# A change to a kernel

A Trainium2 kernel in Tile for eight cores. Each change is traced through the code before it is run; then its result is given, and at the end why.

## The inputs

From the reference program:

~~~python
kernel_name = 'mk_adj_ffn_d1_adj_256_592363'
~~~

The reference program's inputs, by name, type and shape, before any split over the cores:

~~~text
x: bfloat16 [2708, 256]
adj: bfloat16 [2708, 2708]
L0_gnn_gat_W: bfloat16 [3, 256, 256]
L0_gnn_gat_a: bfloat16 [3, 512, 1]
L0_gnn_edge_Wih: bfloat16 [768, 256]
L0_gnn_edge_Whh: bfloat16 [768, 256]
L0_gnn_edge_bih: bfloat16 [768]
L0_gnn_edge_bhh: bfloat16 [768]
L0_gnn_node_Wih: bfloat16 [768, 256]
L0_gnn_node_Whh: bfloat16 [768, 256]
L0_gnn_node_bih: bfloat16 [768]
L0_gnn_node_bhh: bfloat16 [768]
L0_ffn_Wr: bfloat16 [256, 8]
L0_ffn_br: bfloat16 [8]
L0_ffn_W1: bfloat16 [8, 256, 512]
L0_ffn_b1: bfloat16 [8, 512]
L0_ffn_W2: bfloat16 [8, 512, 256]
L0_ffn_b2: bfloat16 [8, 256]
L0_ffn_gamma: bfloat16 [256]
L0_ffn_beta: bfloat16 [256]
~~~

## The kernel

This version passes the check below.

~~~python
import contextlib
import ml_dtypes
import numpy as np
import concourse.bass as bass
from concourse import mybir
from concourse.alu_op_type import AluOpType as OP
from concourse.masks import make_identity
from concourse.mybir import ActivationFunctionType as AF
N, H, NH, F, E = 2708, 256, 3, 512, 8
R = 340
NB = 22
RT = [(0, 128), (128, 128), (256, 84)]
BIG = 1e30
GROUP = [list(range(8))]
f32, bf = mybir.dt.float32, mybir.dt.bfloat16
UNITS = [(t, i, 128, [(i, 128 * t, 0, 128)]) for t in range(2) for i in range(NH)]
UNITS += [(2, 3, 126, [(0, 256, 0, 84), (1, 256, 84, 42)]), (3, 4, 126, [(1, 298, 0, 42), (2, 256, 42, 84)])]
def cb(b):
    return 128 * b if b < 21 else N - 128
def input_shard_spec():
    return {}
def _consts():
    c = np.zeros((128, 5 * 128 + 168), np.float32)
    for u in UNITS:
        for i, r0, p0, n in u[3]:
            for row in (i, 6 + i):
                c[row, 128 * u[1] + p0 : 128 * u[1] + p0 + n] = 1.0
    for k, u in enumerate(UNITS[6:]):
        pat = c[:, 640 + 84 * k : 724 + 84 * k]
        pat[:] = 1.0
        for i, r0, p0, n in u[3]:
            for j in range(n):
                pat[p0 + j, r0 - 256 + j] = 0.0
    d = np.zeros((128, 128 + 7), np.float32)
    d[:, 0:128] = np.eye(128)
    for g in range(4):
        for i in range(3):
            for l in range(2):
                d[32 * g + 3 * l + i, 128 + i] = -1.0
                d[32 * g + 6 + 3 * l + i, 128 + 3 + i] = -1.0
        d[32 * g + 12, 128 + 6] = 1.0
    return c.astype(ml_dtypes.bfloat16), d
def kernel(tc, ins, outs):
    nc = tc.nc
    V, S, G, T, Y = nc.vector, nc.scalar, nc.gpsimd, nc.tensor, nc.sync
    x, adj, out = ins["x"], ins["adj"], outs[0]
    AXX = mybir.AxisListType.X
    pid = nc.partition_id()
    last = pid // 7
    def within(e, lo, hi):
        return nc.s_assert_within(e, lo, hi, skip_runtime_bounds_check_because="pid is below 8")
    start = [within(pid * R + 128 * t - last * 12, 0, N - RT[t][1]) for t in range(3)]
    start42 = within(pid * R + 298 - last * 12, 0, N - 42)
    lnst = [within(pid * 384 + 128 * t - last * (2688 + 128 * t - 2580), 0, N - 128) for t in range(3)]
    shift = within(12 - last * 12, 0, 12)
    cblob_d, cblobf_d = (nc.inline_tensor(c, name=f"cblob{k}") for k, c in enumerate(_consts()))
    with (
        contextlib.ExitStack() as stack,
        tc.sbuf_pool(name="w", bufs=1) as w,
        tc.sbuf_pool(name="ov", bufs=1) as ov,
        tc.sbuf_pool(name="tmp", bufs=2) as tmp,
        tc.psum_pool(name="ps", bufs=4) as ps,
        tc.psum_pool(name="pg", bufs=2) as pg,
        tc.psum_pool(name="pa", bufs=1) as pa,
    ):
        def bank(name, dt=f32):
            return ps.tile([128, 512 if dt == f32 else 1024], dt, name=name, tag="sc")
        ENG = mybir.EngineType
        stack.enter_context(tc.manual_schedule(engines={ENG.PE, ENG.Activation, ENG.DVE, ENG.Pool, ENG.SP}))
        X6 = w.tile([128, 6, H], bf, name="X6")
        G.memset(X6[:, 5, :], 0.0)
        gw = w.tile([128, NH, 2, H], bf, name="gw")
        S.dma_start(out=gw[:], in_=ins["L0_gnn_gat_W"][:, :, :].rearrange("i (h p) g -> p i h g", p=128))
        aq = w.tile([12, 128], bf, name="aq")
        S.dma_start(out=aq[:], in_=ins["L0_gnn_gat_a"][:, :, :].rearrange("i (q p) o -> (i q) (p o)", p=128))
        for t in range(3):
            Y.dma_start(out=X6[:, t, :], in_=x[bass.ds(lnst[t], 128), :])
        A_r = [w.tile([128, N], bf, name=f"A_r{t}") for t in range(3)]
        for t, (o, n) in enumerate(RT):
            Y.dma_start(out=A_r[t][0:n, :], in_=adj[bass.ds(start[t], n), :])
        cbl = w.tile([128, 808], bf, name="cbl")
        cblf = w.tile([128, 135], f32, name="cblf")
        Y.dma_start(out=cblf[:], in_=cblobf_d[:, :])
        Y.dma_start(out=cbl[:], in_=cblob_d[:, :])
        identf, comb = cblf[:, 0:128], cblf[:, 128:135]
        gsh = w.tile([96, 4, H], bf, name="gsh")
        for k, nm in enumerate(["edge_Wih", "edge_Whh", "node_Wih", "node_Whh"]):
            for g in range(3):
                Y.dma_start(out=gsh[32 * g : 32 * g + 32, k], in_=ins["L0_gnn_" + nm][bass.ds(within(pid * 32 + 256 * g, 0, 736), 32), :])
        for t, (o, n) in enumerate(RT):
            Y.dma_start(out=X6[0:n, 3 + t, :], in_=x[bass.ds(start[t], n), :])
        brow = w.tile([128, 2, 2, 512], bf, name="brow")
        G.memset(brow[:], 0.0)
        for k, g_ in enumerate(["edge", "node"]):
            bih, bhh = ins[f"L0_gnn_{g_}_bih"], ins[f"L0_gnn_{g_}_bhh"]
            for j, b_ in enumerate((bih, bhh)):
                Y.dma_start(out=brow[j : j + 1, k, 0, :], in_=b_[0:512].unsqueeze(0))
                Y.dma_start(out=brow[j : j + 1, k, 1, 256 * j : 256 * j + 256], in_=b_[512:768].unsqueeze(0))
        ident = w.tile([128, 128], bf, name="ident")
        make_identity(nc, ident[:])
        ones = w.tile([128, 128], bf, name="ones")
        G.memset(ones[:], 1.0)
        nhalf = w.tile([128, 4], f32, name="nhalf")
        G.memset(nhalf[:], -0.5)
        onef = w.tile([128, 128], f32, name="onef")
        G.memset(onef[:], 1.0)
        noti = w.tile([128, 128], bf, name="noti")
        V.tensor_scalar(out=noti[:], in0=ident[:], scalar1=-1.0, scalar2=1.0, op0=OP.mult, op1=OP.add)
        warm = w.tile([128, 1], f32, name="warm")
        S.activation(out=warm[:], in_=ones[:, 0:1], func=AF.Exp)
        zp = pg.tile([128, 512], f32, name="zp", tag="g")
        V.memset(zp[:], 0.0)
        esend = w.tile([12, 176 + 12 + R], f32, name="esend")
        vown = w.tile([128, 3, 26], bf, name="vown")
        dcol = w.tile([128, 3], f32, name="dcol")
        G.memset(vown[:, :, 12:13], 0.0)
        G.memset(vown[:, :, 25:26], 1.0)
        G.memset(dcol[:], 0.0)
        G.memset(esend[:], 0.0)
        mv = w.tile([128, 6, 2], f32, name="mv")
        rstd = w.tile([128, 6], f32, name="rstd")
        hh = w.tile([128, 6, H], bf, name="hh")
        def rsqrt(dst, src, p, k):
            G.tensor_scalar(out=dst, in0=src, scalar1=1e-5, scalar2=None, op0=OP.add)
            G.tensor_tensor(out=dst, in0=dst, in1=nhalf[0:p, 0:k], op=OP.pow)
        def layer_stats(src, mvs, rs, k):
            st6 = tmp.tile([128, k, 6], f32, name=f"st{k}")
            for t in range(k):
                V.bn_stats(out=st6[:, t], in_=src[:, t])
            for t in range(k):
                V.bn_aggr(out=mvs[:, t], in_=st6[:, t])
            rsqrt(rs, mvs[:, :, 1], 128, k)
        def norm_rows(t):
            V.tensor_scalar(out=hh[:, t], in0=X6[:, t], scalar1=mv[:, t, 0:1], scalar2=rstd[:, t : t + 1], op0=OP.subtract, op1=OP.mult)
        def stream(dst, k):
            for _ in range(k):
                T.matmul(dst[:], lhsT=ones[:], rhs=ones[:, 0:1].broadcast_to([128, 512]), start=True, stop=True)
        def gather(dst, src, pat):
            with tc.collective(replica_groups=GROUP, shared_outs=[dst], sems=1) as cc:
                inc = cc.remote_dma_broadcast_einops(dst, src, remote_sem=cc.sems[0], repeat=pat)
                cc.wait_inc(cc.sems[0], 16, acquire=[dst])
        A_T = w.tile([128, NB, R], bf, name="A_T")
        P_T = ov.tile([128, NB, R], bf, name="P_T", offset=0)
        M_T = ov.tile([128, NB, R], bf, name="M_T", offset=14976)
        dup = 128 - (N - 21 * 128)
        CH = ((0, 8), (8, 8), (16, 6))
        dj = w.tile([128, 128], bf, name="dj")
        def adj_diag(t):
            o, n = RT[t]
            dia = A_r[t][0:n, bass.ds(start[t], n)]
            V.tensor_tensor_reduce(out=dj[0:n, 0:n], in0=dia, in1=ident[0:n, 0:n], scale=1.0, scalar=0.0, op0=OP.mult, op1=OP.add, accum_out=dcol[0:n, t : t + 1])
            V.tensor_tensor(out=dia, in0=dia, in1=noti[0:n, 0:n], op=OP.mult)
        def adj_T(t, c):
            o, n = RT[t]
            b0, nb = CH[c]
            tp = bank("tpa", bf)
            tp3 = tp[:].rearrange("p (b c) -> p b c", b=8)
            for b in range(b0, b0 + nb):
                T.transpose(tp3[:, b - b0, 0:n], A_r[t][0:n, cb(b) : cb(b) + 128], ident[0:n, 0:n])
            dst = A_T[:, b0 : b0 + nb, o : o + n]
            (V.tensor_copy if c == 2 and t else S.copy)(dst, tp3[:, 0:nb, 0:n])
            if c == 2:
                G.memset(A_T[0:dup, 21, o : o + n], 0.0)
        def adj_masks(t, c, m_eng):
            o, n = RT[t]
            b0, nb = CH[c]
            src = A_T[:, b0 : b0 + nb, o : o + n]
            V.tensor_scalar(out=P_T[:, b0 : b0 + nb, o : o + n], in0=src, scalar1=0.0, scalar2=None, op0=OP.is_gt)
            m_eng.tensor_scalar(out=M_T[:, b0 : b0 + nb, o : o + n], in0=src, scalar1=0.0, scalar2=None, op0=OP.is_lt)
        def logits(cols, blocks=range(NB)):
            for m, Z_T in enumerate((P_T, M_T)):
                for b in blocks:
                    j = b % 4
                    T.matmul(zp[32 * j : 32 * j + 13, cols], lhsT=vb[:, b, 13 * m : 13 * m + 13], rhs=Z_T[:, b, cols], start=(m == 0 and b < 4), stop=(m == 1 and b + 4 >= NB), tile_position=(0, 32 * j))
        vall = w.tile([128, 8, 3, 26], bf, name="vall")
        hall = w.tile([128, 8, 3, H], bf, name="hall", tag="hall")
        vb = vall[:].rearrange("p s t k -> p (s t) k")
        hb = hall[:].rearrange("p s t k -> p (s t) k")
        L = ov.tile([12, 8, 182 + R], f32, name="L", offset=91264)
        if True:
            layer_stats(X6[:, 0:3], mv[:, 0:3], rstd[:, 0:3], 3)
            aqp = bank("aqp", bf)
            T.transpose(aqp[:, 0:12], aq[:], ident[0:12, 0:12])
            WT = ov.tile([128, NH, 2, 2, 128], bf, name="WT", offset=42240)
            wt_flat = WT[:].rearrange("p i a b c -> p (i a b c)")
            tpw = [bank(f"tpw{k}", bf) for k in range(2)]
            k = 0
            for i in range(NH):
                for a_ in range(2):
                    for b_ in range(2):
                        T.transpose(tpw[k // 6][:, 128 * (k % 6) : 128 * (k % 6) + 128], gw[:, i, b_, 128 * a_ : 128 * a_ + 128], ident[:])
                        k += 1
            aT = w.tile([128, 12], bf, name="aT")
            V.tensor_copy(aT[:], aqp[:, 0:12])
            S.copy(wt_flat[:, 0:768], tpw[0][:, 0:768])
            S.copy(wt_flat[:, 768:1536], tpw[1][:, 0:768])
            xtp = bank("xtp", bf)
            for t in range(3):
                for b_ in range(2):
                    T.transpose(xtp[:, 128 * (2 * t + b_) : 128 * (2 * t + b_) + 128], X6[:, t, 128 * b_ : 128 * b_ + 128], ident[:])
            xT = w.tile([128, 6, 128], bf, name="xT")
            S.copy(xT[:], xtp[:, 0:768].rearrange("p (k c) -> p k c", k=6))
            wap = bank("wap")
            for b_ in range(2):
                for i in range(NH):
                    for a_ in range(2):
                        T.matmul(wap[:, 6 * b_ + i : 6 * b_ + i + 4 : 3], lhsT=WT[:, i, a_, b_], rhs=aT[:, 4 * i + a_ : 4 * i + a_ + 3 : 2], start=(a_ == 0), stop=(a_ == 1))
            wahl = w.tile([128, 2, 12], bf, name="wahl")
            wap3 = wap[:, 0:12].rearrange("p (b k) -> p b k", b=2)
            V.tensor_copy(wahl[:, :, 0:6], wap3)
            V.tensor_tensor(out=wahl[:, :, 6:12], in0=wap3, in1=wahl[:, :, 0:6], op=OP.subtract)
            adj_diag(0)
            vp = bank("vp")
            for t in range(3):
                for b_ in range(2):
                    T.matmul(vp[:, 12 * t : 12 * t + 12], lhsT=xT[:, 2 * t + b_], rhs=wahl[:, b_], start=(b_ == 0), stop=(b_ == 1))
            for b_ in range(2):
                T.matmul(vp[:, 36:48], lhsT=ones[:], rhs=wahl[:, b_], start=(b_ == 0), stop=(b_ == 1))
            vp4 = vp[:, 0:48].rearrange("p (t h k) -> p t h k", t=4, h=2)
            vhi = w.tile([128, 4, 6], f32, name="vhi")
            V.tensor_copy(vhi[:], vp4[:, :, 0])
            vs4 = w.tile([128, 4, 6], f32, name="vs4")
            V.tensor_tensor(out=vs4[:], in0=vp4[:, :, 1], in1=vhi[:], op=OP.add)
            vf = w.tile([128, 3, 6], f32, name="vf")
            V.tensor_tensor(out=vf[:], in0=mv[:, 0:3, 0:1].broadcast_to([128, 3, 6]), in1=vs4[:, 3:4].broadcast_to([128, 3, 6]), op=OP.mult)
            V.tensor_tensor(out=vf[:], in0=vs4[:, 0:3], in1=vf[:], op=OP.subtract)
            V.tensor_tensor(out=vf[:], in0=vf[:], in1=rstd[:, 0:3].unsqueeze(2).broadcast_to([128, 3, 6]), op=OP.mult)
            vfp = vf[:].rearrange("p t (s i) -> p t s i", s=2)
            vo = vown[:, :, 0:12].rearrange("p t (s l i) -> p t s l i", s=2, l=2)
            V.tensor_copy(vo[:, :, :, 0], vfp)
            V.tensor_tensor(out=vo[:, :, :, 1], in0=vfp, in1=vo[:, :, :, 0], op=OP.subtract)
            V.tensor_copy(vown[:, :, 13:19], vown[:, :, 6:12])
            V.tensor_copy(vown[:, :, 19:25], vown[:, :, 0:6])
            hflat = hall[:].rearrange("p s t k -> p s (t k)")
            vflat = vall[:].rearrange("p s t k -> p s (t k)")
            adj_T(0, 0)
            adj_T(0, 1)
            adj_T(0, 2)
            for t in range(3):
                norm_rows(t)
            adj_diag(1)
            with tc.collective(replica_groups=GROUP, shared_outs=[vflat, hflat], sems=2) as cc:
                cc.remote_dma_broadcast_einops(vflat, vown[:].rearrange("p t k -> p (t k)"), remote_sem=cc.sems[0], repeat="R p f -> S p R f")
                cc.remote_dma_broadcast_einops(hflat, hh[:, 0:3].rearrange("p t k -> p (t k)"), remote_sem=cc.sems[1], repeat="R p f -> S p R f")
                cc.wait_inc(cc.sems[0], 16, acquire=[vflat])
                for c in range(3):
                    adj_masks(0, c, V)
                for c in range(3):
                    adj_T(1, c)
                adj_diag(2)
                for c in range(3):
                    adj_masks(1, c, V)
                for c in range(3):
                    adj_T(2, c)
                logits(slice(0, 256))
                for c in range(3):
                    adj_masks(2, c, V)
                logits(slice(256, R))
                cc.wait_inc(cc.sems[1], 16, acquire=[hflat])
            zs = w.tile([128, R], f32, name="zs")
            V.tensor_copy(zs[:], zp[:, 0:R])
            ez = bank("ez")
            ez3 = ez[:, 0:21].rearrange("p (t k) -> p t k", t=3)
            V.memset(ez[:, 14:21], 0.0)
            for t, (o, n) in enumerate(RT):
                T.matmul(ez3[0:n, t], lhsT=zs[:, o : o + n], rhs=comb, start=True, stop=True)
            nef = w.tile([128, 3, 6], f32, name="nef")
            z7 = w.tile([128, 3, 7], f32, name="z7")
            V.tensor_copy(z7[:], ez3)
            z6 = z7[:, :, 0:6]
            V.scalar_tensor_tensor(out=nef[:], in0=z6, scalar=0.2, in1=z6, op0=OP.mult, op1=OP.min)
            ehl = w.tile([128, 3, 2, 6], bf, name="ehl")
            V.tensor_copy(ehl[:, :, 0], nef[:])
            V.tensor_tensor(out=ehl[:, :, 1], in0=nef[:], in1=ehl[:, :, 0], op=OP.subtract)
            etp, etf = bank("etp", bf), bank("etf")
            for t in range(3):
                T.transpose(etf[0:6, 128 * t : 128 * t + 128], nef[:, t], identf)
            for t in range(3):
                T.transpose(etp[0:12, 128 * t : 128 * t + 128], ehl[:, t].rearrange("p l i -> p (l i)"), ident[:])
            esf, esb = esend[0:6, 176:], esend[:, 0:176].bitcast(bf)
            V.tensor_copy(esf[:, bass.ds(shift, R)], etf[0:6, 0:R])
            V.tensor_copy(esb[:, bass.ds(shift, R)], etp[0:12, 0:R])
            gather(L[:], esend[:, 6:], "R p f -> S p R f")
            cnt = bank("cnt")
            T.matmul(cnt[0:1, 0:3], lhsT=onef[:, 0:1], rhs=z7[:, :, 6], start=True, stop=True)
            cnts = w.tile([1, 2], f32, name="cnts")
            V.tensor_reduce(out=cnts[:, 0:1], in_=cnt[0:1, 0:3], axis=AXX, op=OP.add)
            negs = w.tile([1, 1], mybir.dt.int32, name="negs")
            V.tensor_scalar(out=negs[:], in0=cnts[:, 0:1], scalar1=1.0, scalar2=None, op0=OP.min)
        gT = ov.tile([128, 8, 4, 2, 3, 32], bf, name="gT", offset=78976)
        gTo = w.tile([128, 4, 2, 3, 32], bf, name="gTo")
        tpg = bank("tpg", bf)
        for k in range(4):
            for b_ in range(2):
                T.transpose(tpg[:, 96 * (2 * k + b_) : 96 * (2 * k + b_) + 96], gsh[:, k, 128 * b_ : 128 * b_ + 128], ident[0:96, 0:96])
        S.copy(gTo[:].rearrange("p k b g f -> p (k b g f)"), tpg[:, 0:768])
        gather(gT[:].rearrange("p s k b g f -> p s (k b g f)"), gTo[:].rearrange("p k b g f -> p (k b g f)"), "R p f -> S p R f")
        def gTv(k, b_, g0, g1):
            return gT[:, :, k, b_, g0:g1].rearrange("p s g f -> p g s f")
        hT = w.tile([128, 2, 3, 128], bf, name="hT")
        nsT = w.tile([128, 2, R], bf, name="nsT")
        nsp = {}
        def neighbour_sum(b_, blocks):
            if b_ not in nsp:
                nsp[b_] = pa.tile([128, 512], f32, name=f"nsp{b_}", tag=["rz", "nn"][b_])
            for b in blocks:
                T.matmul(nsp[b_][:, 0:R], lhsT=hb[:, b, 128 * b_ : 128 * b_ + 128], rhs=A_T[:, b], start=(b == 0), stop=(b == NB - 1))
        def neighbour_copy(b_):
            S.copy(nsT[:, b_], nsp[b_][:, 0:R])
        def score_bias(t):
            V.tensor_scalar(out=A_r[t][:], in0=A_r[t][:], scalar1=0.0, scalar2=BIG, op0=OP.is_le, op1=OP.mult)
        score_bias(0)
        Lf = L[0:6, :, 182:]
        ebs = [ov.tile([128, 8 * R], f32, name=f"eb{k}", offset=46336 + 10880 * k) for k in range(3)]
        Ld = tc.dram_tile([6, 8 * R], f32, name="Ld")
        Y.dma_start(out=Ld[:, :].rearrange("i (s c) -> i s c", s=8), in_=Lf)
        def e_load(s, dst):
            for i, r0, p0, m in next(u for u in UNITS if u[1] == s)[3]:
                Y.dma_start(out=dst[p0 : p0 + m], in_=Ld[i, :].partition_broadcast(m))
        def e_broadcast(s, dst, on_dve):
            for k in range(8):
                eb = bank("eb")
                T.matmul(eb[:, 0:R], lhsT=cbl[0:12, 128 * s : 128 * s + 128], rhs=L[:, k, 0 : R // 2].bitcast(bf), start=True, stop=True)
                (V.tensor_copy if k in on_dve else S.copy)(dst[:, R * k : R * k + R], eb[:, 0:R])
        e_load(2, ebs[2])
        W1 = []
        W2 = [None, None]
        def load_W1():
            W1.append(ov.tile([128, E, 2, F], bf, name="W1", offset=29952))
            for b_ in range(2):
                Y.dma_start(out=W1[0][:, :, b_], in_=ins["L0_ffn_W1"][:, 128 * b_ : 128 * b_ + 128].rearrange("e p f -> p e f"))
        def load_W2(j):
            W2[j] = ov.tile([128, E, 2, H], bf, name=f"W2{j}", offset=[68096, 0][j])
            for q in range(2):
                Y.dma_start(out=W2[j][:, :, q], in_=ins["L0_ffn_W2"][:, 256 * j + 128 * q : 256 * j + 128 * q + 128].rearrange("e p d -> p e d"))
        Y.dma_start(out=A_r[2][84:126, :], in_=adj[bass.ds(start[2], 42), :])
        b1q = w.tile([32, 128], bf, name="b1q")
        Y.dma_start(out=b1q[:], in_=ins["L0_ffn_b1"][:, :].rearrange("e (q p) -> (e q) p", p=128))
        Wrb = w.tile([128, 2, E], bf, name="Wrb")
        Y.dma_start(out=Wrb[:], in_=ins["L0_ffn_Wr"][:, :].rearrange("(h p) e -> p h e", p=128))
        brb = w.tile([128, E], bf, name="brb")
        Y.dma_start(out=brb[:], in_=ins["L0_ffn_br"][:].partition_broadcast(128))
        gbb = w.tile([128, 2, H], bf, name="gbb")
        Y.dma_start(out=gbb[:, 0], in_=ins["L0_ffn_gamma"][:].partition_broadcast(128))
        Y.dma_start(out=gbb[:, 1], in_=ins["L0_ffn_beta"][:].partition_broadcast(128))
        rm_d = np.zeros((8, 128, 3), ml_dtypes.bfloat16)
        for r in range(8):
            for t, (o, n) in enumerate(RT):
                for p in range(n):
                    rm_d[r, p, t] = 0.0 if (r == 7 and o + p < 12) else 1.0
        rmt = nc.inline_tensor(rm_d, name="rowmask")
        rmf = w.tile([128, 3], bf, name="rmf")
        Y.dma_start(out=rmf[:], in_=rmt[bass.ds(pid, 1), :, :].squeeze(0))
        xe = w.tile([128, 3, H], f32, name="xe")
        x2 = ov.tile([128, 3, H], f32, name="x2", offset=96896)
        def gru_gates_h(k, t):
            o, n = RT[t]
            rz = pa.tile([128, 512], f32, name="rz", tag="rz")
            nn = pa.tile([128, 512], f32, name="nn", tag="nn")
            T.matmul(rz[0:n], lhsT=ones[:, 0:n], rhs=brow[:, k, 0], start=True, stop=False)
            T.matmul(nn[0:n], lhsT=ones[:, 0:n], rhs=brow[:, k, 1], start=True, stop=False)
            for b_ in range(2):
                T.matmul(rz[0:n], lhsT=hT[:, b_, t, 0:n], rhs=gTv(2 * k + 1, b_, 0, 2), start=False, stop=False)
                T.matmul(nn[0:n, 256:512], lhsT=hT[:, b_, t, 0:n], rhs=gTv(2 * k + 1, b_, 2, 3), start=False, stop=False)
            return rz, nn
        def gru_gates_x(k, t, inT, rz, nn):
            o, n = RT[t]
            for b_ in range(2):
                T.matmul(rz[0:n], lhsT=inT[:, b_, o : o + n], rhs=gTv(2 * k, b_, 0, 2), start=False, stop=(b_ == 1))
            for b_ in range(2):
                T.matmul(nn[0:n, 0:256], lhsT=inT[:, b_, o : o + n], rhs=gTv(2 * k, b_, 2, 3), start=False, stop=(b_ == 1))
        def gru_rz(k, t, rz):
            n = RT[t][1]
            th = tmp.tile([128, 512], bf, name="th")
            S.activation(out=th[0:n], in_=rz[0:n], func=AF.Tanh, scale=0.5)
            return th
        def gru_pre(k, t, th, nn, z=True):
            n = RT[t][1]
            u = tmp.tile([128, H], f32, name="u")
            V.scalar_tensor_tensor(out=u[0:n], in0=th[0:n, 0:256], scalar=1.0, in1=nn[0:n, 256:512], op0=OP.add, op1=OP.mult)
            V.scalar_tensor_tensor(out=u[0:n], in0=u[0:n], scalar=0.5, in1=nn[0:n, 0:256], op0=OP.mult, op1=OP.add)
            if z:
                V.tensor_scalar(out=th[0:n, 256:512], in0=th[0:n, 256:512], scalar1=0.5, scalar2=0.5, op0=OP.mult, op1=OP.add)
            return u
        def gru_n(k, t, u):
            n = RT[t][1]
            nt = tmp.tile([128, H], bf, name="nt")
            S.activation(out=nt[0:n], in_=u[0:n], func=AF.Tanh)
            return nt
        def gru_mix(k, t, th, nt, eng):
            n = RT[t][1]
            dd = tmp.tile([128, H], bf, name="dd")
            eng.tensor_tensor(out=dd[0:n], in0=hh[0:n, 3 + t], in1=nt[0:n], op=OP.subtract)
            eng.tensor_tensor(out=dd[0:n], in0=dd[0:n], in1=th[0:n, 256:512], op=OP.mult)
            eng.tensor_tensor(out=dd[0:n], in0=dd[0:n], in1=nt[0:n], op=OP.add)
            return dd
        def gru_out(k, t, dd):
            n = RT[t][1]
            dst, base = ((xe, X6[0:n, 3 + t]), (x2, xe[0:n, t]))[k]
            V.scalar_tensor_tensor(out=dst[0:n, t], in0=dd[0:n], scalar=dcol[0:n, t : t + 1], in1=base, op0=OP.mult, op1=OP.add)
        class Cell:
            def __init__(self, k, t):
                self.k, self.t = k, t
            def gates_h(self):
                self.rz, self.nn = gru_gates_h(self.k, self.t)
            def gates_x(self):
                gru_gates_x(self.k, self.t, (nsT, esT)[self.k], self.rz, self.nn)
            def gates(self):
                self.gates_h()
                self.gates_x()
            def a1(self):
                self.th = gru_rz(self.k, self.t, self.rz)
            def d1(self):
                self.u = gru_pre(self.k, self.t, self.th, self.nn)
            def a2(self):
                self.nt = gru_n(self.k, self.t, self.u)
            def mix(self, eng=G):
                self.dd = gru_mix(self.k, self.t, self.th, self.nt, eng)
            def d2(self):
                gru_out(self.k, self.t, self.dd)
        mv2 = w.tile([128, 3, 2], f32, name="mv2")
        rs2 = w.tile([128, 3], f32, name="rs2")
        tf = xe
        tb = ov.tile([128, 3, H], bf, name="tb", offset=99968)
        tT = ov.tile([128, 2, 3, 128], bf, name="tT", offset=101504)
        tlo = ov.tile([128, 3, H], bf, name="tlo", offset=53504)
        def norm_stats(t):
            layer_stats(x2[:, t : t + 1], mv2[:, t : t + 1], rs2[:, t : t + 1], 1)
        def norm_apply(t, eng=G):
            V.tensor_scalar(out=tb[:, t], in0=x2[:, t], scalar1=mv2[:, t, 0:1], scalar2=rs2[:, t : t + 1], op0=OP.subtract, op1=OP.mult)
            eng.tensor_scalar(out=tf[:, t], in0=x2[:, t], scalar1=mv2[:, t, 0:1], scalar2=rs2[:, t : t + 1], op0=OP.subtract, op1=OP.mult)
            G.tensor_tensor(out=tlo[:, t], in0=tf[:, t], in1=tb[:, t], op=OP.subtract)
        def norm_T(t):
            tp = bank("tpt", bf)
            for b_ in range(2):
                T.transpose(tp[:, 128 * b_ : 128 * b_ + 128], tb[:, t, 128 * b_ : 128 * b_ + 128], ident[:])
            S.copy(tT[:, :, t], tp[:, 0:256].rearrange("p (a c) -> p a c", a=2))
        GT = ov.tile([128, NH, 2, R], bf, name="GT", offset=104416)
        esT = ov.tile([128, 2, R], bf, name="esT", offset=103040)
        den = w.tile([128, 8], f32, name="den")
        iden = w.tile([128, 8], f32, name="iden")
        mcol = w.tile([128, 8], f32, name="mcol")
        scs = [ov.tile([128, N], f32, name=f"sc{k}", offset=10848 * k) for k in range(2)]
        Bts = [ov.tile([128, NB, 128], bf, name="Bt0", offset=21696), ov.tile([128, NB, 128], bf, name="Bt1", offset=91264)]
        ecs = [ov.tile([128, 6, 128], bf, name="ec0", offset=27328), w.tile([128, 6, 128], bf, name="ec1")]
        def ttr(u, eb, k):
            at, s, n, parts = UNITS[u]
            V.tensor_tensor_reduce(out=scs[k % 2][0:n], in0=eb[0:n, 0:N], in1=A_r[at][0:n], scale=1.0, scalar=BIG / 10, op0=OP.add, op1=OP.min, accum_out=mcol[0:n, u : u + 1])
        fixe = ov.tile([128, 8 * R], f32, name="fixe", offset=29952)
        fixa = ov.tile([128, N], bf, name="fixa", offset=40832)
        neg = nc.values_load(negs[0:1, 0:1], engines=(ENG.DVE, ENG.Pool), min_val=0, max_val=1)
        def negative_entries(u, k):
            at, s, n, parts = UNITS[u]
            with tc.If(neg > 0):
                for i, r0, p0, m in parts:
                    G.dma_start(out=fixe[p0 : p0 + m], in_=Ld[3 + i, :].partition_broadcast(m))
                    G.dma_start(out=fixa[p0 : p0 + m], in_=adj[bass.ds(start42 if r0 == 298 else start[r0 // 128], m), :])
                dia = fixa[0:n, bass.ds(start[min(at, 2)], min(n, 128) if at < 2 else 84)]
                V.tensor_tensor(out=dia, in0=dia, in1=noti[:] if at < 2 else cbl[0:n, 640 + 84 * (at - 2) : 724 + 84 * (at - 2)], op=OP.mult)
                V.tensor_scalar(out=fixa[0:n], in0=fixa[0:n], scalar1=0.0, scalar2=BIG, op0=OP.is_ge, op1=OP.mult)
                V.tensor_tensor(out=fixe[0:n, 0:N], in0=fixe[0:n, 0:N], in1=fixa[0:n], op=OP.add)
                V.tensor_tensor(out=scs[k % 2][0:n], in0=scs[k % 2][0:n], in1=fixe[0:n, 0:N], op=OP.min)
                V.tensor_reduce(out=mcol[0:n, u : u + 1], in_=scs[k % 2][0:n], axis=AXX, op=OP.min)
                V.tensor_scalar(out=mcol[0:n, u : u + 1], in0=mcol[0:n, u : u + 1], scalar1=BIG / 10, scalar2=None, op0=OP.min)
        def exps(u, k):
            n = UNITS[u][2]
            Et = tmp.tile([128, N], bf, name="Et")
            S.activation(out=Et[0:n], in_=scs[k % 2][0:n], func=AF.Exp, scale=-1.0, bias=mcol[0:n, u : u + 1], accum_out=den[0:n, u : u + 1])
            return Et
        def transposed(u, Et, k):
            at, s, n, parts = UNITS[u]
            tps = {}
            for c in (2, 0, 1):
                b0, nb = CH[c]
                tp = bank("tpe", bf)
                tp3 = tp[:].rearrange("p (b c) -> p b c", b=8)
                for b in range(b0, b0 + nb):
                    T.transpose(tp3[:, b - b0, 0:n], Et[0:n, cb(b) : cb(b) + 128], ident[0:n, 0:n])
                tps[c] = tp3
            return tps
        def weigh(u, tps, k, c, eng):
            at, s, n, parts = UNITS[u]
            b0, nb = CH[c]
            src = tps[c]
            if eng is G:
                S.copy(ecs[k % 2][:, 0:nb, 0:n], src[:, 0:nb, 0:n])
                src = ecs[k % 2]
            for i, r0, p0, m in parts:
                eng.tensor_tensor(out=Bts[k % 2][:, b0 : b0 + nb, p0 : p0 + m], in0=src[:, 0:nb, p0 : p0 + m], in1=A_T[:, b0 : b0 + nb, r0 : r0 + m], op=OP.mult)
        def inverse(u):
            n = UNITS[u][2]
            V.tensor_scalar(out=iden[0:n, u : u + 1], in0=den[0:n, u : u + 1], scalar1=1e-30, scalar2=None, op0=OP.max)
            V.reciprocal(iden[0:n, u : u + 1], iden[0:n, u : u + 1])
        def aggregate(u, k):
            n = UNITS[u][2]
            gp = pg.tile([128, H], f32, name="gp", tag="g")
            for b in range(NB):
                T.matmul(gp[0:n], lhsT=Bts[k % 2][:, b, 0:n], rhs=hb[:, b], start=(b == 0), stop=(b == NB - 1))
            return gp
        def normalise(u, gp):
            n = UNITS[u][2]
            gn = tmp.tile([128, H], bf, name="gn")
            S.activation(out=gn[0:n], in_=gp[0:n], func=AF.Copy, scale=iden[0:n, u : u + 1])
            return gn
        def flip(u, gn):
            at, s, n, parts = UNITS[u]
            gt = bank("gt", bf)
            for b_ in range(2):
                T.transpose(gt[:, 128 * b_ : 128 * b_ + n], gn[0:n, 128 * b_ : 128 * b_ + 128], ident[0:n, 0:n])
            gt3 = gt[:, 0:256].rearrange("p (a c) -> p a c", a=2)
            for i, r0, p0, m in parts:
                S.copy(GT[:, i, :, r0 : r0 + m], gt3[:, :, p0 : p0 + m])
        def edge_support(t):
            o, n = RT[t]
            ep = bank("ep")
            ep3 = ep[:, 0:256].rearrange("p (a c) -> p a c", a=2)
            for a_ in range(2):
                for i in range(NH):
                    for b_ in range(2):
                        T.matmul(ep3[:, a_, 0:n], lhsT=gw[:, i, b_, 128 * a_ : 128 * a_ + 128], rhs=GT[:, i, b_, o : o + n], start=(i + b_ == 0), stop=(i + b_ == 3))
            S.mul(esT[:, :, o : o + n], ep3[:, :, 0:n], 1.0 / NH)
        def mixed_mask(t):
            dia = A_r[t][0:126, bass.ds(start[2], 84)]
            k = t - 2
            V.tensor_tensor(out=dia, in0=dia, in1=cbl[0:126, 640 + 84 * k : 724 + 84 * k], op=OP.mult)
            V.tensor_scalar(out=A_r[t][0:126], in0=A_r[t][0:126], scalar1=0.0, scalar2=BIG, op0=OP.is_le, op1=OP.mult)
        def load_Y():
            A_Y = w.tile([128, N], bf, name="A_Y", tag="A_r0")
            Y.dma_start(out=A_Y[0:42, :], in_=adj[bass.ds(start42, 42), :])
            Y.dma_start(out=A_Y[42:126, :], in_=adj[bass.ds(start[2], 84), :])
            A_r.append(A_Y)
        def own_rows():
            tp = bank("tph", bf)
            for b_ in range(2):
                for t in range(3):
                    T.transpose(tp[:, 128 * (3 * b_ + t) : 128 * (3 * b_ + t) + 128], hh[:, 3 + t, 128 * b_ : 128 * b_ + 128], ident[:])
            S.copy(hT[:].rearrange("p a t c -> p (a t c)"), tp[:, 0:768])
        ce, cn = [Cell(0, t) for t in range(3)], [Cell(1, t) for t in range(3)]
        order = [(0, 0), (1, 1), (2, 2), (3, 0), (4, 1), (5, 2), (6, 0), (7, 1)]
        es = [lambda t=t: edge_support(t) for t in range(3)]
        pe = {1: [ce[0].gates], 2: [ce[1].gates], 3: [ce[2].gates], 5: [cn[0].gates], 6: [cn[1].gates_h], 7: [cn[1].gates_x]}
        top = {2: [ce[0].d1], 3: [ce[0].d2, ce[1].d1], 4: [ce[1].d2, ce[2].d1], 5: [ce[2].d2], 6: [cn[0].d1], 7: [cn[0].d2, lambda: norm_stats(0)]}
        act = {2: [ce[0].a2], 3: [ce[1].a2], 4: [ce[2].a2], 6: [cn[0].a2]}
        pool = {2: [ce[0].mix], 3: [ce[1].mix], 4: [ce[2].mix], 6: [cn[0].mix]}
        post = {1: [ce[0].a1], 2: [ce[1].a1], 3: [ce[2].a1], 5: [cn[0].a1], 7: [cn[1].a1]}
        end = {3: [es[0]], 6: [es[1]]}
        def run(table, k):
            for f in table.get(k, []):
                f()
        def ttr_step(k):
            if k == 2:
                load_Y()
            if k == 4:
                e_load(3, ebs[0])
                mixed_mask(2)
            if k == 5:
                e_load(4, ebs[1])
            if k == 6:
                mixed_mask(3)
            ttr(order[k][0], ebs[order[k][1]], k)
            negative_entries(order[k][0], k)
        neighbour_sum(0, range(0, 5))
        e_broadcast(0, ebs[0], (1, 3, 5, 7))
        ttr_step(0)
        neighbour_sum(0, range(5, 15))
        e_broadcast(1, ebs[1], (4, 5, 6, 7))
        neighbour_sum(0, range(15, NB))
        Et = exps(0, 0)
        ttr_step(1)
        neighbour_copy(0)
        G.memset(x2[:, 2], 0.0)
        last = None
        for k, (u, _) in enumerate(order):
            run(top, k)
            tps = transposed(u, Et, k)
            if last:
                gn = normalise(last[0], last[1])
            weigh(u, tps, k, 2, G)
            run(act, k)
            run(pool, k)
            if last:
                flip(last[0], gn)
            weigh(u, tps, k, 0, V)
            weigh(u, tps, k, 1, V)
            inverse(u)
            if k == 0:
                layer_stats(X6[:, 3:6], mv[:, 3:6], rstd[:, 3:6], 3)
                for t in range(3, 6):
                    norm_rows(t)
                neighbour_sum(1, range(NB))
                neighbour_copy(1)
            run(pe, k)
            if k < 7:
                Et = exps(order[k + 1][0], k + 1)
            if k < 6:
                ttr_step(k + 2)
            if k == 7:
                b2t = ov.tile([128, E, H], bf, name="b2t", offset=8192)
                Y.dma_start(out=b2t[:], in_=ins["L0_ffn_b2"][:, :].partition_broadcast(128))
                Wr = w.tile([128, 2, E], f32, name="Wr")
                V.tensor_copy(Wr[:], Wrb[:])
                dhalf = w.tile([128, 2], f32, name="dhalf")
                G.tensor_scalar(out=dhalf[:, 0:1], in0=dcol[:, 2:3], scalar1=0.5, scalar2=None, op0=OP.mult)
                G.tensor_scalar(out=dhalf[:, 1:2], in0=dcol[:, 2:3], scalar1=-0.5, scalar2=None, op0=OP.mult)
            if k == 4:
                load_W2(0)
            if k == 5:
                load_W1()
            if k == 6:
                load_W2(1)
            last = u, aggregate(u, k)
            if k == 0:
                own_rows()
                score_bias(1)
            run(post, k)
            run(end, k)
        tpb = bank("tpb", bf)
        T.transpose(tpb[:, 0:32], b1q[:], ident[0:32, 0:32])
        cn[1].d1()
        b1T = w.tile([128, E, 4], f32, name="b1T")
        V.tensor_copy(b1T[:], tpb[:, 0:32].rearrange("p (e q) -> p e q", e=E))
        cn[1].a2()
        norm_apply(0)
        gn = normalise(last[0], last[1])
        dm = pg.tile([128, 512], f32, name="dm", tag="g")
        cn[2].gates_h()
        flip(last[0], gn)
        es[2]()
        stream(dm, 1)
        cn[1].mix(V)
        cn[1].d2()
        norm_stats(1)
        csp = [bank(f"csp{b_}") for b_ in range(2)]
        def col_sums(t):
            for b_ in range(2):
                T.matmul(csp[b_][:, 0:1], lhsT=tb[:, t, 128 * b_ : 128 * b_ + 128], rhs=rmf[:, t : t + 1], start=(t == 0), stop=(t == 2))
        cn[2].gates_x()
        cn[2].a1()
        th2, wd = cn[2].th, w.tile([128, 2, H], f32, name="wd")
        S.activation(out=wd[0:84, 0], in_=th2[0:84, 256:512], func=AF.Identity, scale=dhalf[0:84, 0:1], bias=dhalf[0:84, 0:1])
        S.activation(out=wd[0:84, 1], in_=th2[0:84, 256:512], func=AF.Identity, scale=dhalf[0:84, 1:2], bias=dhalf[0:84, 0:1])
        norm_apply(1)
        norm_T(0)
        stream(dm, 4)
        norm_T(1)
        col_sums(0)
        col_sums(1)
        stream(dm, 11)
        u = cn[2].u = gru_pre(1, 2, th2, cn[2].nn, False)
        V.tensor_tensor(out=wd[0:84, 0], in0=wd[0:84, 0], in1=hh[0:84, 5], op=OP.mult)
        V.tensor_tensor(out=wd[0:84, 0], in0=wd[0:84, 0], in1=xe[0:84, 2], op=OP.add)
        cn[2].a2()
        V.tensor_tensor(out=wd[0:84, 1], in0=wd[0:84, 1], in1=cn[2].nt[0:84], op=OP.mult)
        V.tensor_tensor(out=x2[0:84, 2], in0=wd[0:84, 1], in1=wd[0:84, 0], op=OP.add)
        norm_stats(2)
        norm_apply(2)
        col_sums(2)
        lgs = w.tile([128, 2, E], f32, name="lgs")
        V.tensor_scalar(out=lgs[:, 0], in0=Wr[:, 0], scalar1=csp[0][:, 0:1], scalar2=None, op0=OP.mult)
        V.scalar_tensor_tensor(out=lgs[:, 1], in0=Wr[:, 1], scalar=csp[1][:, 0:1], in1=lgs[:, 0], op0=OP.mult, op1=OP.add)
        lga = w.tile([128, 8, E], f32, name="lga")
        gather(lga[:], lgs[:, 1], "R p f -> S p R f")
        norm_T(2)
        tTf = tT[:].rearrange("p a t c -> p a (t c)")
        yps = [pa.tile([128, 512], f32, name="yp0", tag="rz"), pa.tile([128, 512], f32, name="yp1", tag="nn")]
        yp = [yps[0][:, 0:256], yps[1][:, 0:256], pg.tile([128, H], f32, name="yp2", tag="g")[:]]
        for t, (o, n) in enumerate(RT):
            T.matmul(yp[t][0:n], lhsT=ident[0:n, 0:n], rhs=tb[0:n, t], start=True, stop=False)
        for t, (o, n) in enumerate(RT):
            G.tensor_tensor(out=x2[0:n, t], in0=x2[0:n, t], in1=gbb[0:n, 1], op=OP.add)
        rt = w.tile([128, 12, 8], f32, name="rt")
        rc = w.tile([128, 8], f32, name="rc")
        V.tensor_reduce(out=rt[:, 0], in_=lga[:].rearrange("p s e -> p e s"), axis=AXX, op=OP.add)
        lgp = bank("lgp")
        stream(dm, 4)
        T.matmul(lgp[:, 0:E], lhsT=onef[:], rhs=rt[:, 0], start=True, stop=True)
        stream(dm, 4)
        for t, (o, n) in enumerate(RT):
            T.matmul(yp[t][0:n], lhsT=ident[0:n, 0:n], rhs=tlo[0:n, t], start=False, stop=False)
        stream(dm, 6)
        V.scalar_tensor_tensor(out=rt[:, 1], in0=lgp[:, 0:E], scalar=1.0 / N, in1=brb[:], op0=OP.mult, op1=OP.add)
        V.tensor_reduce(out=rc[:, 0:1], in_=rt[:, 1], axis=AXX, op=OP.max, negate=True)
        S.activation(out=rt[:, 2], in_=rt[:, 1], func=AF.Exp, bias=rc[:, 0:1], accum_out=rc[:, 1:2])
        S.activation(out=warm[:], in_=rt[:, 2, 0:1], func=AF.Gelu)
        cap = float(np.ceil(N * 1.25 / E))
        V.reciprocal(rc[:, 7:8], rc[:, 1:2])
        V.tensor_scalar(out=rt[:, 3], in0=rt[:, 2], scalar1=rc[:, 7:8], scalar2=cap / N, op0=OP.mult, op1=OP.min)
        V.max(rt[:, 4], rt[:, 3])
        ix = w.tile([128, 8], mybir.dt.uint32, name="ix")
        V.max_index(ix[:], rt[:, 4], rt[:, 3])
        V.tensor_scalar(out=rt[:, 5], in0=rt[:, 4], scalar1=rt[:, 4, 0:1], scalar2=None, op0=OP.subtract)
        S.activation(out=rt[:, 6], in_=rt[:, 5], func=AF.Tanh, scale=0.5)
        late = ov.tile([128, 4096], bf, name="late", offset=58112)
        W1s = late[:, 0:2048].rearrange("p (k h f) -> p k h f", k=2, h=2)
        W2s = late[:, 2048:4096].rearrange("p (k q d) -> p k q d", k=2, q=4)
        b1s = w.tile([128, 2, 4], f32, name="b1s")
        b2s = ov.tile([128, 2, 1, H], bf, name="b2s", offset=12288)
        ev = [V.value_load(ix[0:1, k : k + 1], min_val=0, max_val=E - 1) for k in range(2)]
        for k in range(2):
            V.tensor_copy(W1s[:, k].unsqueeze(1), W1[0][:, bass.ds(ev[k], 1)])
            V.tensor_copy(b1s[:, k].unsqueeze(1), b1T[:, bass.ds(ev[k], 1)])
        hid = ov.tile([128, 2, 4, 384], bf, name="hid", offset=47360)
        kq = [(k, q) for k in range(2) for q in range(4)]
        V.tensor_scalar(out=rt[:, 8], in0=rt[:, 6], scalar1=-1.0, scalar2=1.0, op0=OP.mult, op1=OP.add)
        V.reciprocal(rt[:, 8], rt[:, 8])
        V.scalar_tensor_tensor(out=rt[:, 6], in0=rt[:, 6], scalar=1.0, in1=rt[:, 8], op0=OP.add, op1=OP.mult)
        V.tensor_reduce(out=rc[:, 2:3], in_=rt[:, 6], axis=AXX, op=OP.add)
        V.tensor_tensor(out=rc[:, 3:4], in0=rt[:, 6, 0:1], in1=rt[:, 6, 1:2], op=OP.subtract)
        V.reciprocal(rt[:, 7, 0:1], rc[:, 2:3])
        V.tensor_tensor(out=rc[:, 3:4], in0=rc[:, 3:4], in1=rt[:, 7, 0:1], op=OP.mult)
        def pair_weights():
            S.activation(out=rc[:, 4:5], in_=rc[:, 3:4], func=AF.Tanh, scale=0.5)
            V.tensor_scalar(out=rc[:, 5:6], in0=rc[:, 4:5], scalar1=0.5, scalar2=0.5, op0=OP.mult, op1=OP.add)
            V.tensor_scalar(out=rc[:, 6:7], in0=rc[:, 4:5], scalar1=-0.5, scalar2=0.5, op0=OP.mult, op1=OP.add)
            for k in range(2):
                for j in range(2):
                    V.tensor_scalar(out=W2s[:, k, 2 * j : 2 * j + 2].unsqueeze(1), in0=W2[j][:, bass.ds(ev[k], 1)], scalar1=rc[:, 5 + k : 6 + k], scalar2=None, op0=OP.mult)
            V.tensor_scalar(out=b2s[:, 0], in0=b2t[:, bass.ds(ev[0], 1)], scalar1=rc[:, 5:6], scalar2=None, op0=OP.mult)
            V.scalar_tensor_tensor(out=b2s[:, 1], in0=b2t[:, bass.ds(ev[1], 1)], scalar=rc[:, 6:7], in1=b2s[:, 0], op0=OP.mult, op1=OP.add)
        for k, q in kq:
            if (k, q) == (0, 2):
                pair_weights()
            hp = bank("hp")
            for b_ in range(2):
                T.matmul(hp[:, 0:R], lhsT=W1s[:, k, b_, 128 * q : 128 * q + 128], rhs=tTf[:, b_, 0:R], start=(b_ == 0), stop=(b_ == 1))
            S.activation(out=hid[:, k, q, 0:R], in_=hp[:, 0:R], func=AF.Gelu, bias=b1s[:, k, q : q + 1])
        for t, (o, n) in enumerate(RT):
            for k, q in kq:
                T.matmul(yp[t][0:n], lhsT=hid[:, k, q, o : o + n], rhs=W2s[:, k, q], start=False, stop=(k == 1 and q == 3))
                if k == 1 and q == 0:
                    T.matmul(yp[t][0:n], lhsT=ident[0:n, 0:n], rhs=b2s[0:n, 1, 0], start=False, stop=False)
        fin = ov.tile([128, 3, H], bf, name="fin", offset=66304)
        yt = ov.tile([128, 3, H], f32, name="yt", offset=29952)
        mv3 = w.tile([128, 3, 2], f32, name="mv3")
        rs3 = w.tile([128, 3], f32, name="rs3")
        oall = w.tile([128, 3, 8, H], bf, name="oall", tag="hall")
        body = out[0 : 7 * R, :].rearrange("(s r) d -> r s d", r=R)
        def last_stats(t):
            n = RT[t][1]
            st6 = tmp.tile([128, 6], f32, name="stn")
            V.bn_stats(out=st6[0:n], in_=yp[t][0:n])
            V.bn_aggr(out=mv3[0:n, t], in_=st6[0:n])
            rsqrt(rs3[0:n, t : t + 1], mv3[0:n, t, 1:2], n, 1)
        def last_center(t):
            n = RT[t][1]
            V.scalar_tensor_tensor(out=yt[0:n, t], in0=yp[t][0:n], scalar=mv3[0:n, t, 0:1], in1=gbb[0:n, 0], op0=OP.subtract, op1=OP.mult)
        def last_scale(t):
            n = RT[t][1]
            V.scalar_tensor_tensor(out=fin[0:n, t], in0=yt[0:n, t], scalar=rs3[0:n, t : t + 1], in1=x2[0:n, t], op0=OP.mult, op1=OP.add)
        with tc.collective(replica_groups=GROUP, shared_outs=[oall[:]], sems=3) as cc:
            def send(t):
                n = RT[t][1]
                cc.remote_dma_broadcast_einops(oall[0:n, t], fin[0:n, t], remote_sem=cc.sems[t], repeat="R p f -> S p R f")
            def store(t):
                o, n = RT[t]
                cc.wait_inc(cc.sems[t], 16, acquire=[oall[0:n, t]])
                Y.dma_start(out=body[o : o + n], in_=oall[0:n, t, 0:7])
                skip = 12 if t == 0 else 0
                base = N - R + o
                S.dma_start(out=out[base + skip : base + n, :], in_=oall[skip:n, t, 7])
            last_stats(0)
            last_center(0)
            last_stats(1)
            last_scale(0)
            send(0)
            last_center(1)
            last_stats(2)
            last_scale(1)
            send(1)
            last_center(2)
            last_scale(2)
            send(2)
            for t in range(3):
                store(t)
~~~

## The check

Each version is built for the chip and then run in the instruction-level simulator with its race detector on. The run must end, and the outputs must be finite and agree with the reference within bounds. A version can fail by a data race, a semaphore race, a deadlock, NaN or inf, wrong values, a read of memory that it has not written, or a refusal by the build. The simulator fills memory that was never written with NaN and refuses most reads of bytes that still belong to an earlier tile. Tile gives a tile its slot at its first write; tiles of one tag take their slots in the order in which the code first writes them, while other ready work may be reordered; a deadlock over slots is found when the kernel is built.

## Change 1, to the kernel above

~~~diff
--- before.py
+++ after.py
@@ -5,6 +5,8 @@
 from concourse import mybir
 from concourse.alu_op_type import AluOpType as OP
 from concourse.masks import make_identity
+from concourse.kernels.custom_comms.operand import get_peer_info
+from concourse.libnrt import PhysicalAddress, logical_to_physical_core_id
 from concourse.mybir import ActivationFunctionType as AF
 N, H, NH, F, E = 2708, 256, 3, 512, 8
 R = 340
@@ -19,6 +21,12 @@
     return 128 * b if b < 21 else N - 128
 def input_shard_spec():
     return {}
+def _to_first(arm):
+    rank = arm.logical % 8
+    def address(r):
+        pa = PhysicalAddress.from_phys(logical_to_physical_core_id(arm.logical - rank + r, arm.node_id_4))
+        return PhysicalAddress(arm.pa.node_id, pa.rid, pa.pnc)
+    return rank, [get_peer_info(address(r), address(0)) for r in range(8)]
 def _consts():
     c = np.zeros((128, 5 * 128 + 168), np.float32)
     for u in UNITS:
@@ -750,14 +758,21 @@
         with tc.collective(replica_groups=GROUP, shared_outs=[oall[:]], sems=3) as cc:
             def send(t):
                 n = RT[t][1]
-                cc.remote_dma_broadcast_einops(oall[0:n, t], fin[0:n, t], remote_sem=cc.sems[t], repeat="R p f -> S p R f")
+                for arm in tc.SwitchCoreId([ENG.Pool], n=512):
+                    rank, to = _to_first(arm)
+                    if rank:
+                        cc.remote_dma(oall[0:n, t, rank], fin[0:n, t], remote_sem=cc.sems[t], pid=to[rank].peer_pid, routing_id=to[rank].peer_routing_id, dma_engine_mask=to[rank].peer_dma_mask)
+                    else:
+                        if t == 0:
+                            cc.wait_entry_barrier(synchronizes=[oall[:]])
+                        cc.wait_inc(cc.sems[t], sum(to[r].peer_dma_mask.bit_count() for r in range(1, 8)), acquire=[oall[0:n, t]])
             def store(t):
                 o, n = RT[t]
-                cc.wait_inc(cc.sems[t], 16, acquire=[oall[0:n, t]])
-                Y.dma_start(out=body[o : o + n], in_=oall[0:n, t, 0:7])
+                Y.dma_start(out=body[o : o + n, 1:7], in_=oall[0:n, t, 1:7])
                 skip = 12 if t == 0 else 0
                 base = N - R + o
                 S.dma_start(out=out[base + skip : base + n, :], in_=oall[skip:n, t, 7])
+                S.dma_start(out=out[o : o + n, :], in_=fin[0:n, t])
             last_stats(0)
             last_center(0)
             last_stats(1)
@@ -770,5 +785,6 @@
             last_center(2)
             last_scale(2)
             send(2)
-            for t in range(3):
-                store(t)
+            with tc.If(pid == 0):
+                for t in range(3):
+                    store(t)
~~~

### Trace

1. Hunks in order.
 - Imports: `get_peer_info`, `PhysicalAddress`, `logical_to_physical_core_id`. No buffer.
 - `_to_first(arm)`: a rank `arm.logical % 8` and eight peer records, each from `address(r)` to `address(0)`. Host-side only.
 - `send(t)`: the broadcast into every core's `oall[0:n, t]` becomes a Pool switch over core ids. Ranks 1 to 7 write `oall[0:n, t, rank]` with `cc.sems[t]`; rank 0 waits on `cc.sems[t]`, with an entry barrier at t = 0.
 - `store(t)`: the 16-count wait leaves; the main store covers slices 1 to 6, slice 7 is as before, and a new store sends `fin` to `out[o : o + n]`.
 - Last hunk: the three stores go under `tc.If(pid == 0)`.

2. Names. Are `ENG`, `pid`, `fin`, `oall` still the intended objects? `ENG = mybir.EngineType` is set inside the pools and not rebound. `last` is rebound to None and then to a tuple, but `pid` comes from `nc.partition_id()` and keeps that value; `pid=to[rank].peer_pid` is only a keyword. `rank, to` are local to `send`. All four names resolve.

3. Rows covered on core 0.
 - t = 0: o = 0, n = 128. `body[0:128, 1:7]` and `oall[0:128, 0, 1:7]` are both 128 x 6 x 256. With `body` as `r s d`, these are rows 340s + 0..127 for s = 1..6.
 - t = 1: o = 128, n = 128. t = 2: o = 256, n = 84, ending at row 339 of each shard.
 - Slice 0 comes from `out[o : o + n, :]` with `fin[0:n, t]`: rows 0..127, 128..255, 256..339. Core 0 has `start[0] = 0`, so its `fin` holds exactly those rows.
 - Slice 7: base = 2368 + o, skip 12 at t = 0, so rows 2380..2495, then 2496..2623, then 2624..2707. Core 7 starts at 7*340 - 12 = 2368, so its partitions match.
 - Slices 1..6 cover rows 340..2379. The union is 0..2707, with no row written twice.

4. Does any store read unwritten `oall` bytes? `oall[:, :, 0]` now has no writer. The reads are `oall[0:n, t, 1:7]` and `oall[skip:n, t, 7]`, so slice 0 is never read. At t = 2 the readers use partitions 0..83 and each sender writes `oall[0:84, 2, rank]`. Every byte read has one writer.

5. Semaphore counts. Before, 16 increments from eight sources met each `wait_inc`. Now, per t, rank r sends with `dma_engine_mask=to[r].peer_dma_mask`, and core 0 waits for the sum of `bit_count()` over r = 1..7. Both sides take the mask from the same record, `get_peer_info(address(r), address(0))`. If each engine posts one increment, as the Trainium skill states for DMA completion, where each participating engine's last descriptor is a strongly ordered +1, the count is met only when all seven have landed. How `remote_dma` counts is not printed. Could a t = 1 send feed the t = 0 wait? `cc.sems[t]` is a separate semaphore per tile, so no partial sum can be filled from another tile.

6. Removed waits. `store` lost `cc.wait_inc(cc.sems[t], 16, acquire=...)`. On core 0 it is replaced in `send(t)` by a wait with `acquire=[oall[0:n, t]]`. The stores on SP and Activation then read `oall`, and Tile orders a read of a tile after the acquire that hands it over. On ranks 1 to 7 nothing reads `oall`, so no wait is owed there. No slice `fin[0:n, t]` has a later writer on any core once it is sent, so an outstanding remote read of it is safe.

7. Slot of `oall`. It has tag "hall" with bufs=1, so it takes the bytes of `hall`. Can rank 3 write core 0's slot while core 0's `aggregate` still reads `hb`? Core 0 passes `wait_entry_barrier(synchronizes=[oall[:]])` at t = 0, and the collective declares `shared_outs=[oall[:]]`. For senders, the barrier must sit in `remote_dma`; those lines are not printed. By time, rank 3 sends after the router `gather(lga...)`, whose result needs core 0's `lgs`. That depends on `csp`, then `norm_stats(2)`, then `cn[2]`, whose `gates_x` reads `esT` from `GT`, fed by all of core 0's aggregations. So core 0's last read of `hall` already precedes any sender's `fin`, through data. The overwrite is ordered even without the barrier.

8. Blocking on Pool. On core 0 `send(0)` stalls Pool ahead of the `rsqrt` of `last_stats(2)`. Who must move for it to end? Ranks 1 to 7 need their own `last_scale(0)`, which needs their first Pool `rsqrt` and nothing more from core 0 after the router gather, barrier signal aside. At t = 1 and t = 2 the senders have no wait on core 0's data. Core 0 resumes, finishes tile 2 and waits again. Core 0's barrier wait needs peers that reach their own collective, which they do unconditionally. No cycle appears.

9. Operands. Remote DMAs go from SBUF to SBUF, stores from SBUF to DRAM on SP and Activation, all in bf16, with no PSUM operand and no new SBUF tile. `address(0)` to itself is also computed for r = 0, but that record is used neither in the sum nor in a send. Whether `get_peer_info` refuses a core paired with itself is not printed. The switch has 512 arms on Pool; rank 0 recurs in 64 of them, each emitting its own wait.

10. `tc.If(pid == 0)`. Cores 1 to 7 no longer write `out` at all, where each used to write all of it. Is that read? The check says that the outputs are finite and agree with the reference; which cores' copies it takes is not printed. If all eight copies are compared, seven hold NaN and the version fails so. If the first core's copy is taken, step 3 shows it complete. The printed lines do not decide it.

11. Weighing. Data, counts, slot order and progress all close on core 0. The riskiest new access is the remote write into the slot of `hall`; the `lga` gather and the entry barrier close it. What remains open is the seven unwritten output copies, followed by the unprinted handling of barrier and waits inside switch arms. No printed line shows a failure, so the forecast is a pass, with NaN in the other cores' outputs as the leading alternative.

Verdict before the run: it passes the check (chance of passing: 60 in 100).

### Result

The version passed the check.

## Why change 1 passed

A near version read memory that it had not written, or went out of bounds:

~~~text
concourse.bass_interp.WorkerFailure: Worker process crashed during simulation: 3 (exit code 1), 6 (exit code 1)
Worker 3 raised RuntimeError: Attempt to read data for sbuf tensor oall_1735 (id: 146) accessed memory that's potentially conflicting with
- hall_198 (line 184, id: 33)
(The other workers' errors are in this exception's `raised`, and on stderr.)
~~~

From that version to this one:

~~~diff
--- before.py
+++ after.py
@@ -786,4 +786,5 @@
             last_scale(2)
             send(2)
-            for t in range(3):
-                store(t)
+            with tc.If(pid == 0):
+                for t in range(3):
+                    store(t)
~~~

Only core 0 receives now. In `send(t)` ranks 1 to 7 push `fin[0:n, t]` into core 0's `oall[0:n, t, rank]`; no core writes `oall` on ranks 1 to 7. There its slot, tag "hall", still holds the gathered `hall`. So the riskiest access is the read of `oall` in `store`, and `with tc.If(pid == 0):` keeps it off those cores.

The near version differs only by lacking that line. It stops with worker 3 reading `oall_1735` over bytes potentially conflicting with `hall_198`: the rule that a read of bytes still belonging to an earlier tile is refused. Worker 6 crashed too, likely the same way; its text is not printed. No wait could have helped: at the join of the switch the arms that announce no count are padded up to the largest, so ranks 1 to 7 pass without data.

On core 0, `cc.wait_inc(..., acquire=[oall[0:n, t]])` makes the stores wait for the summed mask counts, which all seven senders supply. Slice 0 is never read, since `fin` is stored directly. The starting kernel's unconditional stores were safe because its broadcast filled `oall` on every core.

On a chip. No chip run of this version is shown, and a pass in the simulator leaves that open.

The trace in hindsight. Step 6 decided it, with "On ranks 1 to 7 nothing reads `oall`", though the closing step named the remote write into `hall`'s slot as riskiest and never named the `If` as the guard.

Step 8 is false: "finishes tile 2 and waits again". By default `cc.wait_inc` executes nothing and holds no engine; later users of the acquired buffer wait. The stall of Pool with which step 8 opens is false in the same way, so far as it rests on that wait. Step 9 is false: "each emitting its own wait"; in each of the 64 rank-0 arms `cc.wait_inc` declares a count and emits no instruction.

The rows and counts of steps 3 to 5 recount correctly. The result settles step 10's doubt, since unwritten outputs on cores 1 to 7 do not fail the check, and step 9's about `get_peer_info`. How `remote_dma` counts stayed a guess, now borne out.

To carry over. When a broadcast into every core becomes a push to one core, check that each read of the destination is confined to that core, because elsewhere, if nothing else writes it, the slot still holds the tag's earlier tile or memory that was never written.
